# A change to a kernel

A Trainium2 kernel in raw Bass. Each change is traced through the code before it is run; then its result is given, and at the end why.

## The inputs

From the reference program:

~~~python
kernel_name = 'mk_audio_tower_d1_tok_audfeat512_r4_60b278'
~~~

The reference program's inputs, by name, type and shape:

~~~text
x: float32 [64, 750, 2]
L0_tok_W: float32 [256, 128]
L0_tok_b: float32 [128]
L0_tok_gamma: float32 [128]
L0_tok_beta: float32 [128]
L0_attn_W_ih: float32 [512, 128]
L0_attn_W_hh: float32 [512, 128]
L0_attn_b_ih: float32 [512]
L0_attn_b_hh: float32 [512]
L0_ffn_gw1: float32 [128, 64]
L0_ffn_gb1: float32 [64]
L0_ffn_gw2: float32 [64, 8]
L0_ffn_gb2: float32 [8]
L0_ffn_we1: float32 [8, 128, 256]
L0_ffn_be1: float32 [8, 256]
L0_ffn_we2: float32 [8, 256, 128]
L0_ffn_be2: float32 [8, 128]
~~~

## The kernel

This version passes the check below. Parts that the changes do not touch are left out, as marked.

~~~python
from contextlib import ExitStack
import concourse.bass as bass
from concourse import mybir
F32 = mybir.dt.float32
F16 = mybir.dt.float16
U32 = mybir.dt.uint32
ALU = mybir.AluOpType
ACT = mybir.ActivationFunctionType
AX = mybir.AxisListType
P = 128
D = 128
B = 64
STRIDE = 128
PATCHES = 10
CHUNKS = PATCHES + 1
TILES = PATCHES * B // P
NE = 8
HC = 2
G4 = 4
TOK_EPS = 1e-3
LN_EPS = 1e-5
GH = 64
W1 = GH + NE * HC * P
PARTS = 4
PART_ENDS = [0] + [GH + (k + 1) * (W1 - GH) // PARTS for k in range(PARTS)]
HALF1 = PART_ENDS[PARTS // 2]
A_X, A_W = 0, 3 * B
A_COLS = A_W + 2 * D
C_ID, C_BE1, C_IOTA, C_GB1, C_GW2, C_BIH, C_BHH, C_WIH = 0, 128, 144, 152, 153, 161, 165, 169
C_COLS = C_WIH + G4 * D
X_WHH = (CHUNKS - 3) * B
X_COLS = X_WHH + G4 * D
R_BE2, R_TOKB, R_LSTMB = 0, 128, 256
R_COLS = R_LSTMB + G4 * D
EXP1 = float(1 << 23)
HH_TO, HH_BACK = 203 * EXP1, 51 * EXP1
# ... lines 37 to 39 left out
LOADS = ["first", "rows", "affine", "cols", "xrest", "we1a", "we1b", "we2a", "we2b"]
FRONT = (
# ... lines 42 to 46 left out
PER_TILE = (
# ... lines 48 to 51 left out
    + ["hs_turned", "h_added", "ln_stats", "ln_mean", "ln_var", "ln_rstd", "xf_ready", "xf_turned", "xf_hi", "xf_lo"]
    + ["z_done", "z_ready", "logits_done", "top_found", "top_index", "neg_max", "tanh_logits",
       "one_minus", "one_minus_inv", "exps", "exp_sum", "exp_sum_inv", "gap", "gap_tanh", "weight1", "weight2",
       "index_f", "part1", "part2", "comb", "comb_turned", "combT_ready", "bias_done", "acc_begun"]
    + [f"mm1_{e}" for e in range(NE)] + [f"gelu_{e}" for e in range(NE)]
    + [f"mm2_{e}" for e in range(NE)] + [f"acc_{e}" for e in range(NE)]
)
def audio_tower(nc, first, rows, affine, cols, xrest, we1, we2, out):
    with ExitStack() as ctx:
        def sb(name, shape, dt=F32):
            return ctx.enter_context(nc.sbuf_tensor(name, shape, dt))
        def bank(name):
            return ctx.enter_context(nc.psum_tensor(name, [P, 512], F32))
        def sem(name):
            return ctx.enter_context(nc.semaphore(name))
# ... lines 67 to 75 left out
        we1_hi = sb("we1_hi", [P, W1], F16)
        we1_lo = sb("we1_lo", [P, W1], F16)
# ... lines 78 to 87 left out
        res = sb("res", [P, TILES, D])
        centred = sb("centred", [P, TILES, D])
        xn = sb("xn", [P, TILES, D])
        xnT = sb("xnT", [P, TILES, P])
# ... lines 92 to 95 left out
        xg = sb("xg", [P, TILES, 2, G4, B])
        bias = sb("bias", [P, G4])
        cell = [sb(f"cell{p}", [P, 5, B]) for p in (0, 1)]
        pre = sb("pre", [P, G4, B])
        fi = sb("fi", [P, 2, B])
        tanhc = sb("tanhc", [P, B])
        h2 = sb("h2", [P, 2, B])
        h_hi = sb("h_hi", [P, 2, B], F16)
        h_lo = sb("h_lo", [P, 2, B], F16)
        lnbn = sb("lnbn", [P, 6])
        lnmv = sb("lnmv", [P, 2])
        lnve = sb("lnve", [P, 1])
        lnrs = sb("lnrs", [P, 1])
        xf = sb("xf", [P, D])
        xf_hi = sb("xf_hi", [P, P], F16)
        xf_lo = sb("xf_lo", [P, P], F16)
        zT = sb("zT", [GH + 1, P])
        top = sb("top", [P, NE])
        top_i = sb("top_i", [P, NE], U32)
        top_f = sb("top_f", [P, 2])
        nmax = sb("nmax", [P, 1])
        th = sb("th", [P, NE])
        den = sb("den", [P, NE])
        rden = sb("rden", [P, NE])
        ex = sb("ex", [P, NE])
        esum = sb("esum", [P, 1])
        rsum = sb("rsum", [P, 1])
# ... lines 123 to 125 left out
        tw2 = sb("tw2", [P, 1])
        cp1 = sb("cp1", [P, NE])
        cp2 = sb("cp2", [P, NE])
        comb = sb("comb", [P, NE])
        combT = sb("combT", [NE, P])
        hidT = [sb(f"hidT{k}", [P, HC, P]) for k in range(4)]
        hid_ps = [bank("hid0"), bank("hid1")]
        y_ps = [bank("y0"), bank("y1")]
        gate_ps = bank("gate_ps")
        turn_ps = bank("turn_ps")
        lg_ps = bank("lg_ps")
        cb_ps = bank("cb_ps")
# ... lines 138 to 140 left out
        F = {n: sem(f"f_{n}") for n in FRONT}
        S = {n: sem(n) for n in PER_TILE}
        stored = sem("stored")
        ident = cols_sb[:, C_ID:C_ID + P]
        iota = cols_sb[:, C_IOTA:C_IOTA + NE]
# ... lines 146 to 148 left out
        up_w1 = scale_w1[:, 1:2].bitcast(F32)
# ... lines 150 to 174 left out
        def _(pool):
# ... lines 176 to 182 left out
            def rstd_of(t, ln):
                pool.wait_ge(S[f"ve_{ln}"], t + 1)
                nc.gpsimd.tensor_tensor(rstd[:, t:t + 1], ve[:, t:t + 1], neg_half[:], ALU.pow
                                        ).then_inc(S[f"rstd_{ln}"], 1)
            def ln_rstd(t):
                pool.wait_ge(S["ln_var"], t + 1)
                nc.gpsimd.tensor_tensor(lnrs[:], lnve[:], neg_half[:, 0:1], ALU.pow).then_inc(S["ln_rstd"], 1)
            def add_bias(t):
                pool.wait_ge(S["xg"], t + 1)
                nc.gpsimd.tensor_tensor(xg[:, t], xg[:, t], bias[:].unsqueeze(1).unsqueeze(3).to_broadcast([P, 2, G4, B]),
                                        ALU.add).then_inc(S["biased"], 1)
            rstd_of(0, "a")
            rstd_of(0, "b")
            pool.wait_ge(load["cols"], 16)
            nc.gpsimd.tensor_tensor(bias[:], cols_sb[:, C_BIH:C_BIH + G4], cols_sb[:, C_BHH:C_BHH + G4], ALU.add
                                    ).then_inc(F["bias_sum"], 1)
            pool.wait_ge(F["bias_sum"], 1)
            nc.gpsimd.tensor_scalar(bias[:, 1:], bias[:, 1:], 0.5, None, ALU.mult).then_inc(F["bias_half"], 1)
            pool.wait_ge(F["bias_half"], 1)
            for t, ln in ((1, "a"), (1, "b"), (2, "a"), (2, "b"), (3, "a")):
                rstd_of(t, ln)
            ln_rstd(0)
            rstd_of(3, "b")
            rstd_of(4, "a")
            rstd_of(4, "b")
            add_bias(2)
            add_bias(3)
            add_bias(4)
            for t in range(1, TILES):
                ln_rstd(t)
        @block.tensor
        def _(pe):
            def chunks(t, k):
                c = (2 * t + k) * B
                return first_sb[:, c:c + 2 * B] if c < 2 * B else xrest_sb[:, c - 3 * B:c - B]
# ... lines 218 to 228 left out
            def warm(n):
                for _ in range(n):
                    pe.matmul(lg_ps[:, 384:512], idle[:], idle[:], start=True, stop=True)
# ... lines 232 to 235 left out
            def turn_xn(t):
                pe.wait_ge(S["xn"], t + 1)
                if t >= 1:
                    pe.wait_ge(S["xnT"], t)
                pe.transpose(turn_ps[:, 0:P], xn[:, t, :], ident).then_inc(S["turned"], 1)
            def gate_inputs(t):
                pe.wait_ge(S["xnT"], t + 1)
                for g in range(G4):
                    mm = pe.matmul(by_gate(pre_ps[t], g), wih_sb[:, g * D:(g + 1) * D], xnT[:, t, :],
                                   start=t >= 2 and g == 0, stop=True, skip_group_check=True)
                mm.then_inc(S["pre"], 1)
# ... lines 247 to 258 left out
            def turn_h(t):
                pe.wait_ge(S["h_ready1"], t + 1)
                if t >= 1:
                    pe.wait_ge(S["xf_lo"], t)
                pe.transpose(turn_ps[:, 0:P], h2[:].rearrange("q s b -> q (s b)"), ident).then_inc(S["hs_turned"], 1)
            def turn_xf(t):
                pe.wait_ge(S["xf_ready"], t + 1)
                pe.transpose(turn_ps[:, P:2 * P], xf[:], ident).then_inc(S["xf_turned"], 1)
            def three(dst, c0, c1):
                pe.matmul(dst, we1_hi[:, c0:c1], xf_hi[:], start=True, stop=False)
                pe.matmul(dst, we1_hi[:, c0:c1], xf_lo[:], start=False, stop=False)
                return pe.matmul(dst, we1_lo[:, c0:c1], xf_hi[:], start=False, stop=True)
            def split_part(k):
                pe.wait_ge(F["w1_hi"], k + 1)
                pe.wait_ge(F["w1_lo"], k + 1)
            def gate_hidden(t):
                pe.wait_ge(S["xf_hi"], t + 1)
                pe.wait_ge(S["xf_lo"], t + 1)
                if t == 0:
                    split_part(0)
                if t >= 1:
                    pe.wait_ge(S["top_index"], t)
                three(lg_ps[0:GH, 0:P], 0, GH).then_inc(S["z_done"], 1)
            def gate_logits(t):
                pe.wait_ge(S["z_ready"], t + 1)
                pe.matmul(lg_ps[:, P:P + NE], zT[:], cols_sb[0:GH + 1, C_GW2:C_GW2 + NE], start=True, stop=True
                          ).then_inc(S["logits_done"], 1)
            def turn_comb(t):
                pe.wait_ge(S["comb"], t + 1)
                if t >= 1:
                    pe.wait_ge(S["acc_begun"], t)
                pe.transpose(cb_ps[0:NE, 0:P], comb[:], ident).then_inc(S["comb_turned"], 1)
            def expert_bias(t):
                pe.wait_ge(S["combT_ready"], t + 1)
                pe.matmul(cb_ps[:, P:2 * P], combT[:], rows_sb[:, R_BE2:R_BE2 + D], start=True, stop=True
                          ).then_inc(S["bias_done"], 1)
            def mm1(t, e):
                if e >= 2:
                    pe.wait_ge(S[f"gelu_{e - 2}"], t + 1)
                elif t >= 1:
                    pe.wait_ge(S[f"gelu_{NE - 2 + e}"], t)
                if t == 0 and e % 2 == 0:
                    split_part(e // 2)
                for j in range(HC):
                    c = GH + (HC * e + j) * P
                    mm = three(hid_ps[e % 2][:, j * P:(j + 1) * P], c, c + P)
                mm.then_inc(S[f"mm1_{e}"], 1)
            def mm2(t, e):
                pe.wait_ge(S[f"gelu_{e}"], t + 1)
                if e % 2 == 0 and e >= 4:
                    pe.wait_ge(S[f"acc_{e - 3}"], t + 1)
                elif e % 2 == 0 and t >= 1:
                    pe.wait_ge(S[f"acc_{NE - 3 + e}"], t)
                for j in range(HC):
                    mm = pe.matmul(y_ps[e // 2 % 2][:, (e % 2) * D:(e % 2 + 1) * D], hidT[e % 4][:, j, :],
                                   we2_sb[:, e, j, :], start=j == 0, stop=j == 1)
                mm.then_inc(S[f"mm2_{e}"], 1)
# ... lines 316 to 348 left out
            gate_inputs(2)
            warm(WARM[4])
            pe.wait_ge(S["xnT"], 3)
            turn_h(0)
            recur(1, 0)
            warm(WARM[5])
            turn_xf(0)
            warm(WARM[6])
            for n in ("we2a", "we2b"):
                pe.wait_ge(load[n], 16)
            def tile(t, lstm, begin_next):
                gate_hidden(t)
                mm1(t, 0)
                mm1(t, 1)
                if t == 0:
                    turn_xn(3)
                    gate_inputs(3)
                gate_logits(t)
                mm2(t, 0)
                mm1(t, 2)
                mm2(t, 1)
                if lstm:
                    recur(t + 1, 1)
                mm1(t, 3)
                if t == 0:
                    turn_xn(4)
                    gate_inputs(4)
                    pe.wait_ge(S["xg"], 4)
                mm2(t, 2)
                mm1(t, 4)
                if t == 0:
                    pe.wait_ge(S["xg"], 5)
                turn_comb(t)
                mm2(t, 3)
                mm1(t, 5)
                expert_bias(t)
                mm2(t, 4)
                if lstm:
                    turn_h(t + 1)
                mm1(t, 6)
                mm2(t, 5)
                mm1(t, 7)
                mm2(t, 6)
                if begin_next:
                    recur(t + 2, 0)
                mm2(t, 7)
                if lstm:
                    turn_xf(t + 1)
            for t in range(TILES):
                tile(t, t < TILES - 1, t < TILES - 2)
        @block.scalar
        def _(act):
            act.wait_ge(F["neg_half"], 1)
            nc.scalar.activation(tgap[:], neg_half[:], ACT.Gelu).then_inc(F["table"], 1)
            def xnT_copy(t):
                act.wait_ge(S["turned"], t + 1)
                nc.scalar.copy(xnT[:, t, :], turn_ps[:, 0:P]).then_inc(S["xnT"], 1)
            def xg_copy(t):
                act.wait_ge(S["pre"], t + 1)
                nc.scalar.copy(xg[:, t].rearrange("q s g b -> q (s g b)"), pre_ps[t][:]).then_inc(S["xg"], 1)
            def gates(t, p, src, ready, n):
                act.wait_ge(ready, n)
                if t >= 1 or p == 1:
                    act.wait_ge(S[f"h_ready{1 - p}"], t + p)
                nc.scalar.activation(cell[p][:, 1:5, :], src, ACT.Tanh).then_inc(S[f"gates_ready{p}"], 1)
            def tanh_cell(t, p):
                act.wait_ge(S[f"cell_ready{p}"], t + 1)
                if t >= 1 or p == 1:
                    act.wait_ge(S[f"h_ready{1 - p}"], t + p)
                nc.scalar.activation(tanhc[:], cell[1 - p][:, 0, :], ACT.Tanh, scale=0.5
                                     ).then_inc(S[f"tanhc_ready{p}"], 1)
# ... lines 420 to 436 left out
            def w1_high(k):
                c0, c1 = PART_ENDS[k:k + 2]
                if k == 0:
                    act.wait_ge(F["w1_scale"], 1)
                nc.scalar.activation(we1_hi[:, c0:c1], we1_sb[:, c0:c1], ACT.Copy, scale=down_w1
                                     ).then_inc(F["w1_hi"], 1)
# ... lines 443 to 454 left out
            w1_high(1)
            def xf_high(t):
                act.wait_ge(S["xf_turned"], t + 1)
                if t >= 1:
                    act.wait_ge(S[f"mm1_{NE - 1}"], t)
                nc.scalar.activation(xf_hi[:], turn_ps[:, P:2 * P], ACT.Copy, scale=up_w1).then_inc(S["xf_hi"], 1)
            def gelu(t, e):
                act.wait_ge(S[f"mm1_{e}"], t + 1)
                if e >= 4:
                    act.wait_ge(S[f"mm2_{e - 4}"], t + 1)
                elif t >= 1:
                    act.wait_ge(S[f"mm2_{e + 4}"], t)
                for j in range(HC):
                    c = C_BE1 + HC * e + j
                    a = nc.scalar.activation(hidT[e % 4][:, j, :], hid_ps[e % 2][:, j * P:(j + 1) * P], ACT.Gelu,
                                             bias=cols_sb[:, c:c + 1], scale=W1_BACK)
                a.then_inc(S[f"gelu_{e}"], 1)
            def z(t):
                act.wait_ge(S["z_done"], t + 1)
                if t >= 1:
                    act.wait_ge(S["logits_done"], t)
                nc.scalar.activation(zT[0:GH, :], lg_ps[0:GH, 0:P], ACT.Relu, bias=cols_sb[0:GH, C_GB1:C_GB1 + 1],
                                     scale=W1_BACK).then_inc(S["z_ready"], 1)
            def tanh_logits(t):
                act.wait_ge(S["neg_max"], t + 1)
                nc.scalar.activation(th[:], top[:], ACT.Tanh, bias=nmax[:], scale=0.5).then_inc(S["tanh_logits"], 1)
            def tanh_gap(t):
                act.wait_ge(S["gap"], t + 1)
                nc.scalar.activation(tgap[:], ngap[:], ACT.Tanh, scale=-0.5).then_inc(S["gap_tanh"], 1)
            def combT_copy(t):
                act.wait_ge(S["comb_turned"], t + 1)
                if t >= 1:
                    act.wait_ge(S["bias_done"], t)
                nc.scalar.copy(combT[:], cb_ps[0:NE, 0:P]).then_inc(S["combT_ready"], 1)
            def tile(t, lstm):
                if lstm:
                    gates(t + 1, 0, pre[:], S["pre_ready0"], t + 1)
                z(t)
                if lstm:
                    tanh_cell(t + 1, 0)
                gelu(t, 0)
                gelu(t, 1)
                if t == 0:
                    xnT_copy(3)
                    xg_copy(3)
                tanh_logits(t)
                gelu(t, 2)
                tanh_gap(t)
                if lstm:
                    gates(t + 1, 1, pre[:], S["pre_ready1"], t + 2)
                gelu(t, 3)
                if lstm:
                    tanh_cell(t + 1, 1)
                if t == 0:
                    xnT_copy(4)
                    xg_copy(4)
                gelu(t, 4)
                combT_copy(t)
                gelu(t, 5)
                gelu(t, 6)
                gelu(t, 7)
                if lstm:
                    xf_high(t + 1)
            xf_high(0)
            w1_high(2)
            w1_high(3)
            for t in range(TILES):
                tile(t, t < TILES - 1)
        @block.vector
        def _(dve):
            def once(ins, name):
                ins.then_inc(F[name], 1)
                dve.wait_ge(F[name], 1)
            def step(ins, name, t):
                ins.then_inc(S[name], 1)
                dve.wait_ge(S[name], t + 1)
            def centre_scale(dst, src, mean, rs):
                return nc.vector.tensor_scalar(dst, src, mean, rs, ALU.subtract, ALU.mult)
            def cell_update(t, p):
                dve.wait_ge(S[f"gates_ready{p}"], t + 1)
                step(nc.vector.scalar_tensor_tensor(fi[:], cell[p][:, 2:4, :], 1.0, cell[p][:, 0:2, :],
                                                    ALU.add, ALU.mult), f"fi_ready{p}", t)
                nc.vector.scalar_tensor_tensor(cell[1 - p][:, 0, :], fi[:, 0, :], 0.5, fi[:, 1, :],
                                               ALU.mult, ALU.add).then_inc(S[f"cell_ready{p}"], 1)
            def hidden(t, p):
                dve.wait_ge(S[f"tanhc_ready{p}"], t + 1)
                if t >= 1:
                    dve.wait_ge(S[f"rec_done{1 - p}"], t)
                    dve.wait_ge(S["hs_turned"], t)
                o = cell[p][:, 4, :]
                nc.vector.scalar_tensor_tensor(h_hi[:, p, :], o, 1.0, tanhc[:], ALU.add, ALU.mult
                                               ).then_inc(S[f"h_hi{p}"], 1)
                nc.vector.scalar_tensor_tensor(h2[:, p, :], o, 1.0, tanhc[:], ALU.add, ALU.mult
                                               ).then_inc(S[f"h_ready{p}"], 1)
                dve.wait_ge(S[f"h_hi{p}"], t + 1)
                dve.wait_ge(S[f"h_ready{p}"], t + 1)
                nc.vector.tensor_tensor(h_lo[:, p, :], h2[:, p, :], h_hi[:, p, :], ALU.subtract
                                        ).then_inc(S[f"h_lo{p}"], 1)
            def add_pre(t, p):
                if t >= 2 and p == 0:
                    dve.wait_ge(S["biased"], t - 1)
# ... lines 556 to 585 left out
                    named(nc.vector.scalar_tensor_tensor(row, centred[:, t, :], rs, beta, ALU.mult, ALU.add), "res")
# ... lines 587 to 598 left out
            def fronts(*stages):
                for t, stage in stages:
                    front(t, stage)
# ... lines 602 to 615 left out
            last.then_inc(F["hh_lo"], 1)
            fronts((1, 7))
            dve.wait_ge(F["cell_zero"], 1)
            cell_update(0, 0)
            fronts((2, 3))
            hidden(0, 0)
            fronts((2, 4), (2, 5), (2, 6))
# ... lines 623 to 630 left out
            for k, (sign, bits) in enumerate(((-1.0, (127 + W1_UP) * EXP1), (1.0, 127 * EXP1))):
                last = nc.vector.tensor_scalar(scale_w1[:, k:k + 1], v_w1[:, 2:3], sign, bits, ALU.mult, ALU.add)
            once(last, "w1_scale")
            cell_update(0, 1)
            fronts((3, 1), (3, 2))
            hidden(0, 1)
            def w1_low(k):
                c0, c1 = PART_ENDS[k:k + 2]
                dve.wait_ge(F["w1_hi"], k + 1)
                nc.vector.scalar_tensor_tensor(we1_lo[:, c0:c1], we1_sb[:, c0:c1], down_w1, we1_hi[:, c0:c1],
                                               ALU.mult, ALU.subtract).then_inc(F["w1_lo"], 1)
            def ln_first(t):
                dve.wait_ge(S["hs_turned"], t + 1)
                step(nc.vector.scalar_tensor_tensor(res[:, t, :], turn_ps[:, 0:P], 0.5, res[:, t, :],
                                                    ALU.mult, ALU.add), "h_added", t)
                step(nc.vector.bn_stats(lnbn[:], res[:, t, :]), "ln_stats", t)
                step(nc.vector.bn_aggr(lnmv[:], lnbn[:]), "ln_mean", t)
                nc.vector.tensor_scalar(lnve[:], lnmv[:, 1:2], LN_EPS, None, ALU.add).then_inc(S["ln_var"], 1)
            def ln_last(t):
                dve.wait_ge(S["ln_rstd"], t + 1)
                if t >= 1:
                    dve.wait_ge(S["xf_turned"], t)
                centre_scale(xf[:], res[:, t, :], lnmv[:, 0:1], lnrs[:]).then_inc(S["xf_ready"], 1)
            def xf_low(t):
                dve.wait_ge(S["xf_hi"], t + 1)
                nc.vector.scalar_tensor_tensor(xf_lo[:], turn_ps[:, P:2 * P], up_w1, xf_hi[:], ALU.mult, ALU.subtract
                                               ).then_inc(S["xf_lo"], 1)
            def top_two(t):
                dve.wait_ge(S["logits_done"], t + 1)
                step(nc.vector.max(top[:], lg_ps[:, P:P + NE]), "top_found", t)
                nc.vector.tensor_scalar(nmax[:], top[:, 0:1], -0.5, None, ALU.mult).then_inc(S["neg_max"], 1)
                nc.vector.max_index(top_i[:], top[:], lg_ps[:, P:P + NE]).then_inc(S["top_index"], 1)
            def softmax_gap(t):
                dve.wait_ge(S["tanh_logits"], t + 1)
                step(nc.vector.tensor_scalar(den[:], th[:], -1.0, 1.0, ALU.mult, ALU.add), "one_minus", t)
                step(nc.vector.reciprocal(rden[:], den[:]), "one_minus_inv", t)
                step(nc.vector.scalar_tensor_tensor(ex[:], th[:], 1.0, rden[:], ALU.add, ALU.mult), "exps", t)
                step(nc.vector.tensor_reduce(esum[:], ex[:], AX.X, ALU.add), "exp_sum", t)
                step(nc.vector.reciprocal(rsum[:], esum[:]), "exp_sum_inv", t)
                nc.vector.scalar_tensor_tensor(ngap[:], ex[:, 1:2], -1.0, rsum[:], ALU.add, ALU.mult
                                               ).then_inc(S["gap"], 1)
                dve.wait_ge(S["top_index"], t + 1)
                nc.vector.tensor_copy(top_f[:], top_i[:, 0:2]).then_inc(S["index_f"], 1)
            def combine_weights(t):
                dve.wait_ge(S["gap_tanh"], t + 1)
                nc.vector.tensor_scalar(tw1[:], tgap[:], 0.5, 0.5, ALU.mult, ALU.add).then_inc(S["weight1"], 1)
                nc.vector.tensor_scalar(tw2[:], tgap[:], -0.5, 0.5, ALU.mult, ALU.add).then_inc(S["weight2"], 1)
                dve.wait_ge(S["weight1"], t + 1)
                dve.wait_ge(S["index_f"], t + 1)
                nc.vector.tensor_scalar(cp1[:], iota, top_f[:, 0:1], tw1[:], ALU.is_equal, ALU.mult
                                        ).then_inc(S["part1"], 1)
                dve.wait_ge(S["weight2"], t + 1)
                step(nc.vector.tensor_scalar(cp2[:], iota, top_f[:, 1:2], tw2[:], ALU.is_equal, ALU.mult),
                     "part2", t)
                dve.wait_ge(S["part1"], t + 1)
                if t >= 1:
                    dve.wait_ge(S[f"acc_{NE - 1}"], t)
                step(nc.vector.tensor_tensor(comb[:], cp1[:], cp2[:], ALU.add), "comb", t)
            def acc_begin(t):
                dve.wait_ge(S["bias_done"], t + 1)
                step(nc.vector.tensor_tensor(res[:, t, :], res[:, t, :], cb_ps[:, P:2 * P], ALU.add),
                     "acc_begun", t)
            def accumulate(t, b):
                dve.wait_ge(S[f"mm2_{2 * b + 1}"], t + 1)
                for e in (2 * b, 2 * b + 1):
                    step(nc.vector.scalar_tensor_tensor(res[:, t, :], y_ps[b % 2][:, (e % 2) * D:(e % 2 + 1) * D],
                                                        comb[:, e:e + 1], res[:, t, :], ALU.mult, ALU.add),
                         f"acc_{e}", t)
            def tile(t, lstm, begin_next):
                if t >= 1:
                    xf_low(t)
                if lstm:
                    cell_update(t + 1, 0)
                    hidden(t + 1, 0)
                top_two(t)
                softmax_gap(t)
                if lstm:
                    add_pre(t + 1, 1)
                combine_weights(t)
                if lstm:
                    cell_update(t + 1, 1)
                    hidden(t + 1, 1)
                acc_begin(t)
                accumulate(t, 0)
                accumulate(t, 1)
                if lstm:
                    ln_first(t + 1)
                accumulate(t, 2)
                if lstm:
                    ln_last(t + 1)
                if begin_next:
                    add_pre(t + 2, 0)
                accumulate(t, 3)
            ln_first(0)
            w1_low(0)
            ln_last(0)
            add_pre(1, 0)
            w1_low(1)
            xf_low(0)
            fronts((3, 3), (3, 4), (4, 0), (3, 5), (4, 1), (3, 6), (4, 2), (3, 7), (4, 3), (4, 4), (4, 5))
            w1_low(2)
            fronts((4, 6))
            w1_low(3)
            fronts((4, 7))
            for t in range(TILES):
                tile(t, t < TILES - 1, t < TILES - 2)
WARM = (24, 20, 10, 10, 10, 10, 10)
def kernel(x, L0_tok_W, L0_tok_b, L0_tok_gamma, L0_tok_beta, L0_attn_W_ih, L0_attn_W_hh, L0_attn_b_ih,
           L0_attn_b_hh, L0_ffn_gw1, L0_ffn_gb1, L0_ffn_gw2, L0_ffn_gb2, L0_ffn_we1, L0_ffn_be1, L0_ffn_we2,
# ... lines 740 to 778 left out
    args = [nc.dram_tensor(n, a.shape, F32, kind="ExternalInput").ap() for n, a in arrays.items()]
    out = nc.dram_tensor("out", (B, PATCHES, D), F32, kind="ExternalOutput").ap()
# ... lines 781 to 784 left out
~~~

## The check

Each version is built for the chip and then run in the instruction-level simulator with its race detector on. The run must end, and the outputs must be finite and agree with the reference within bounds. A version can fail by a data race, a semaphore race, a deadlock, NaN or inf, wrong values, a read of memory that it has not written, or a refusal by the build. The simulator fills memory that was never written with NaN and refuses most reads of bytes that still belong to an earlier tile. The race detector takes semaphore waits and drains, with what follows from them, as order. Queue order serves between TensorE's matmuls and transposes, except in the row-tile case below; on another engine it does not order a compute instruction's write after an earlier compute instruction's read, whatever the distance. It also counts as data races, when nothing orders them, two engines on one PSUM bank and 32-partition quadrant, reads included; two matmuls from different row tiles of one tiling mode into one bank and quadrant; and two Pool instructions in which different Q7 cores both read or both write the same 16 partitions, the cores being counted from each operand's start partition. A wait on an engine's compute instruction covers its earlier compute instructions. Most reads of SBUF or PSUM bytes last written under another tensor's name are refused, padding included.

## Change 1, to the kernel above

~~~diff
--- before.py
+++ after.py
@@ -52,7 +52,7 @@
     + ["hs_turned", "h_added", "ln_stats", "ln_mean", "ln_var", "ln_rstd", "xf_ready", "xf_turned", "xf_hi", "xf_lo"]
     + ["z_done", "z_ready", "logits_done", "top_found", "top_index", "neg_max", "tanh_logits",
        "one_minus", "one_minus_inv", "exps", "exp_sum", "exp_sum_inv", "gap", "gap_tanh", "weight1", "weight2",
-       "index_f", "part1", "part2", "comb", "comb_turned", "combT_ready", "bias_done", "acc_begun"]
+       "index_f", "part1", "part2", "comb", "comb_turned", "combT_ready", "bias_done", "bias_added"]
     + [f"mm1_{e}" for e in range(NE)] + [f"gelu_{e}" for e in range(NE)]
     + [f"mm2_{e}" for e in range(NE)] + [f"acc_{e}" for e in range(NE)]
 )
@@ -107,8 +107,8 @@
         lnve = sb("lnve", [P, 1])
         lnrs = sb("lnrs", [P, 1])
         xf = sb("xf", [P, D])
-        xf_hi = sb("xf_hi", [P, P], F16)
-        xf_lo = sb("xf_lo", [P, P], F16)
+        xf_hi = sb("xf_hi", [P, 2, P], F16)
+        xf_lo = sb("xf_lo", [P, 2, P], F16)
         zT = sb("zT", [GH + 1, P])
         top = sb("top", [P, NE])
         top_i = sb("top_i", [P, NE], U32)
@@ -126,7 +126,7 @@
         tw2 = sb("tw2", [P, 1])
         cp1 = sb("cp1", [P, NE])
         cp2 = sb("cp2", [P, NE])
-        comb = sb("comb", [P, NE])
+        comb = sb("comb", [P, 2, NE])
         combT = sb("combT", [NE, P])
         hidT = [sb(f"hidT{k}", [P, HC, P]) for k in range(4)]
         hid_ps = [bank("hid0"), bank("hid1")]
@@ -191,6 +191,13 @@
                 pool.wait_ge(S["xg"], t + 1)
                 nc.gpsimd.tensor_tensor(xg[:, t], xg[:, t], bias[:].unsqueeze(1).unsqueeze(3).to_broadcast([P, 2, G4, B]),
                                         ALU.add).then_inc(S["biased"], 1)
+            def hidden_low(t, p):
+                pool.wait_ge(S[f"h_hi{p}"], t + 1)
+                pool.wait_ge(S[f"h_ready{p}"], t + 1)
+                if t >= 1:
+                    pool.wait_ge(S[f"rec_done{1 - p}"], t)
+                nc.gpsimd.tensor_tensor(h_lo[:, p, :], h2[:, p, :], h_hi[:, p, :], ALU.subtract
+                                        ).then_inc(S[f"h_lo{p}"], 1)
             rstd_of(0, "a")
             rstd_of(0, "b")
             pool.wait_ge(load["cols"], 16)
@@ -199,17 +206,28 @@
             pool.wait_ge(F["bias_sum"], 1)
             nc.gpsimd.tensor_scalar(bias[:, 1:], bias[:, 1:], 0.5, None, ALU.mult).then_inc(F["bias_half"], 1)
             pool.wait_ge(F["bias_half"], 1)
-            for t, ln in ((1, "a"), (1, "b"), (2, "a"), (2, "b"), (3, "a")):
-                rstd_of(t, ln)
+            rstd_of(1, "a")
+            rstd_of(1, "b")
+            rstd_of(2, "a")
+            hidden_low(0, 0)
+            rstd_of(2, "b")
+            rstd_of(3, "a")
+            hidden_low(0, 1)
             ln_rstd(0)
+            hidden_low(1, 0)
             rstd_of(3, "b")
             rstd_of(4, "a")
+            add_bias(2)
+            hidden_low(1, 1)
             rstd_of(4, "b")
-            add_bias(2)
-            add_bias(3)
-            add_bias(4)
-            for t in range(1, TILES):
-                ln_rstd(t)
+            for t in range(TILES - 1):
+                if t < 2:
+                    add_bias(3 + t)
+                if t + 2 < TILES:
+                    hidden_low(t + 2, 0)
+                ln_rstd(t + 1)
+                if t + 2 < TILES:
+                    hidden_low(t + 2, 1)
         @block.tensor
         def _(pe):
             def chunks(t, k):
@@ -264,10 +282,10 @@
             def turn_xf(t):
                 pe.wait_ge(S["xf_ready"], t + 1)
                 pe.transpose(turn_ps[:, P:2 * P], xf[:], ident).then_inc(S["xf_turned"], 1)
-            def three(dst, c0, c1):
-                pe.matmul(dst, we1_hi[:, c0:c1], xf_hi[:], start=True, stop=False)
-                pe.matmul(dst, we1_hi[:, c0:c1], xf_lo[:], start=False, stop=False)
-                return pe.matmul(dst, we1_lo[:, c0:c1], xf_hi[:], start=False, stop=True)
+            def three(dst, c0, c1, t):
+                pe.matmul(dst, we1_hi[:, c0:c1], xf_hi[:, t % 2], start=True, stop=False)
+                pe.matmul(dst, we1_hi[:, c0:c1], xf_lo[:, t % 2], start=False, stop=False)
+                return pe.matmul(dst, we1_lo[:, c0:c1], xf_hi[:, t % 2], start=False, stop=True)
             def split_part(k):
                 pe.wait_ge(F["w1_hi"], k + 1)
                 pe.wait_ge(F["w1_lo"], k + 1)
@@ -278,7 +296,7 @@
                     split_part(0)
                 if t >= 1:
                     pe.wait_ge(S["top_index"], t)
-                three(lg_ps[0:GH, 0:P], 0, GH).then_inc(S["z_done"], 1)
+                three(lg_ps[0:GH, 0:P], 0, GH, t).then_inc(S["z_done"], 1)
             def gate_logits(t):
                 pe.wait_ge(S["z_ready"], t + 1)
                 pe.matmul(lg_ps[:, P:P + NE], zT[:], cols_sb[0:GH + 1, C_GW2:C_GW2 + NE], start=True, stop=True
@@ -286,8 +304,8 @@
             def turn_comb(t):
                 pe.wait_ge(S["comb"], t + 1)
                 if t >= 1:
-                    pe.wait_ge(S["acc_begun"], t)
-                pe.transpose(cb_ps[0:NE, 0:P], comb[:], ident).then_inc(S["comb_turned"], 1)
+                    pe.wait_ge(S["bias_added"], t)
+                pe.transpose(cb_ps[0:NE, 0:P], comb[:, t % 2], ident).then_inc(S["comb_turned"], 1)
             def expert_bias(t):
                 pe.wait_ge(S["combT_ready"], t + 1)
                 pe.matmul(cb_ps[:, P:2 * P], combT[:], rows_sb[:, R_BE2:R_BE2 + D], start=True, stop=True
@@ -301,7 +319,7 @@
                     split_part(e // 2)
                 for j in range(HC):
                     c = GH + (HC * e + j) * P
-                    mm = three(hid_ps[e % 2][:, j * P:(j + 1) * P], c, c + P)
+                    mm = three(hid_ps[e % 2][:, j * P:(j + 1) * P], c, c + P, t)
                 mm.then_inc(S[f"mm1_{e}"], 1)
             def mm2(t, e):
                 pe.wait_ge(S[f"gelu_{e}"], t + 1)
@@ -349,53 +367,56 @@
             gate_inputs(2)
             warm(WARM[4])
             pe.wait_ge(S["xnT"], 3)
+            recur(1, 0)
             turn_h(0)
-            recur(1, 0)
             warm(WARM[5])
             turn_xf(0)
+            recur(1, 1)
+            gate_hidden(0)
+            turn_xn(3)
+            gate_inputs(3)
+            gate_logits(0)
+            turn_xn(4)
+            gate_inputs(4)
             warm(WARM[6])
             for n in ("we2a", "we2b"):
                 pe.wait_ge(load[n], 16)
-            def tile(t, lstm, begin_next):
-                gate_hidden(t)
+            pe.wait_ge(S["xg"], 3)
+            def iteration(t):
+                if t + 2 < TILES:
+                    recur(t + 2, 0)
+                if t + 1 < TILES:
+                    turn_h(t + 1)
                 mm1(t, 0)
                 mm1(t, 1)
-                if t == 0:
-                    turn_xn(3)
-                    gate_inputs(3)
-                gate_logits(t)
                 mm2(t, 0)
                 mm1(t, 2)
                 mm2(t, 1)
-                if lstm:
-                    recur(t + 1, 1)
                 mm1(t, 3)
                 if t == 0:
-                    turn_xn(4)
-                    gate_inputs(4)
-                    pe.wait_ge(S["xg"], 4)
+                    pe.wait_ge(S["xg"], TILES)
+                turn_comb(t)
+                if t + 2 < TILES:
+                    recur(t + 2, 1)
                 mm2(t, 2)
+                if t + 1 < TILES:
+                    turn_xf(t + 1)
                 mm1(t, 4)
-                if t == 0:
-                    pe.wait_ge(S["xg"], 5)
-                turn_comb(t)
+                expert_bias(t)
                 mm2(t, 3)
+                if t + 1 < TILES:
+                    gate_hidden(t + 1)
                 mm1(t, 5)
-                expert_bias(t)
                 mm2(t, 4)
-                if lstm:
-                    turn_h(t + 1)
+                if t + 1 < TILES:
+                    gate_logits(t + 1)
                 mm1(t, 6)
                 mm2(t, 5)
                 mm1(t, 7)
                 mm2(t, 6)
-                if begin_next:
-                    recur(t + 2, 0)
                 mm2(t, 7)
-                if lstm:
-                    turn_xf(t + 1)
             for t in range(TILES):
-                tile(t, t < TILES - 1, t < TILES - 2)
+                iteration(t)
         @block.scalar
         def _(act):
             act.wait_ge(F["neg_half"], 1)
@@ -455,9 +476,9 @@
             w1_high(1)
             def xf_high(t):
                 act.wait_ge(S["xf_turned"], t + 1)
-                if t >= 1:
-                    act.wait_ge(S[f"mm1_{NE - 1}"], t)
-                nc.scalar.activation(xf_hi[:], turn_ps[:, P:2 * P], ACT.Copy, scale=up_w1).then_inc(S["xf_hi"], 1)
+                if t >= 2:
+                    act.wait_ge(S[f"mm1_{NE - 1}"], t - 1)
+                nc.scalar.activation(xf_hi[:, t % 2], turn_ps[:, P:2 * P], ACT.Copy, scale=up_w1).then_inc(S["xf_hi"], 1)
             def gelu(t, e):
                 act.wait_ge(S[f"mm1_{e}"], t + 1)
                 if e >= 4:
@@ -486,40 +507,49 @@
                 if t >= 1:
                     act.wait_ge(S["bias_done"], t)
                 nc.scalar.copy(combT[:], cb_ps[0:NE, 0:P]).then_inc(S["combT_ready"], 1)
-            def tile(t, lstm):
-                if lstm:
-                    gates(t + 1, 0, pre[:], S["pre_ready0"], t + 1)
-                z(t)
-                if lstm:
-                    tanh_cell(t + 1, 0)
+            gates(1, 0, pre[:], S["pre_ready0"], 1)
+            w1_high(2)
+            tanh_cell(1, 0)
+            w1_high(3)
+            xf_high(0)
+            gates(1, 1, pre[:], S["pre_ready1"], 2)
+            z(0)
+            xnT_copy(3)
+            tanh_cell(1, 1)
+            xg_copy(3)
+            xnT_copy(4)
+            xg_copy(4)
+            tanh_logits(0)
+            tanh_gap(0)
+            def iteration(t):
+                lstm, after = t + 2 < TILES, t + 1 < TILES
+                if lstm:
+                    gates(t + 2, 0, pre[:], S["pre_ready0"], t + 2)
                 gelu(t, 0)
                 gelu(t, 1)
-                if t == 0:
-                    xnT_copy(3)
-                    xg_copy(3)
-                tanh_logits(t)
+                if lstm:
+                    tanh_cell(t + 2, 0)
                 gelu(t, 2)
-                tanh_gap(t)
-                if lstm:
-                    gates(t + 1, 1, pre[:], S["pre_ready1"], t + 2)
                 gelu(t, 3)
-                if lstm:
-                    tanh_cell(t + 1, 1)
-                if t == 0:
-                    xnT_copy(4)
-                    xg_copy(4)
+                combT_copy(t)
+                if lstm:
+                    gates(t + 2, 1, pre[:], S["pre_ready1"], t + 3)
+                if after:
+                    xf_high(t + 1)
                 gelu(t, 4)
-                combT_copy(t)
+                if lstm:
+                    tanh_cell(t + 2, 1)
+                if after:
+                    z(t + 1)
                 gelu(t, 5)
                 gelu(t, 6)
+                if after:
+                    tanh_logits(t + 1)
                 gelu(t, 7)
-                if lstm:
-                    xf_high(t + 1)
-            xf_high(0)
-            w1_high(2)
-            w1_high(3)
+                if after:
+                    tanh_gap(t + 1)
             for t in range(TILES):
-                tile(t, t < TILES - 1)
+                iteration(t)
         @block.vector
         def _(dve):
             def once(ins, name):
@@ -530,26 +560,25 @@
                 dve.wait_ge(S[name], t + 1)
             def centre_scale(dst, src, mean, rs):
                 return nc.vector.tensor_scalar(dst, src, mean, rs, ALU.subtract, ALU.mult)
-            def cell_update(t, p):
+            def forget_input(t, p):
                 dve.wait_ge(S[f"gates_ready{p}"], t + 1)
-                step(nc.vector.scalar_tensor_tensor(fi[:], cell[p][:, 2:4, :], 1.0, cell[p][:, 0:2, :],
-                                                    ALU.add, ALU.mult), f"fi_ready{p}", t)
+                nc.vector.scalar_tensor_tensor(fi[:], cell[p][:, 2:4, :], 1.0, cell[p][:, 0:2, :],
+                                               ALU.add, ALU.mult).then_inc(S[f"fi_ready{p}"], 1)
+            def new_cell(t, p):
+                dve.wait_ge(S[f"fi_ready{p}"], t + 1)
                 nc.vector.scalar_tensor_tensor(cell[1 - p][:, 0, :], fi[:, 0, :], 0.5, fi[:, 1, :],
                                                ALU.mult, ALU.add).then_inc(S[f"cell_ready{p}"], 1)
             def hidden(t, p):
                 dve.wait_ge(S[f"tanhc_ready{p}"], t + 1)
                 if t >= 1:
                     dve.wait_ge(S[f"rec_done{1 - p}"], t)
+                    dve.wait_ge(S[f"h_lo{p}"], t)
                     dve.wait_ge(S["hs_turned"], t)
                 o = cell[p][:, 4, :]
                 nc.vector.scalar_tensor_tensor(h_hi[:, p, :], o, 1.0, tanhc[:], ALU.add, ALU.mult
                                                ).then_inc(S[f"h_hi{p}"], 1)
                 nc.vector.scalar_tensor_tensor(h2[:, p, :], o, 1.0, tanhc[:], ALU.add, ALU.mult
                                                ).then_inc(S[f"h_ready{p}"], 1)
-                dve.wait_ge(S[f"h_hi{p}"], t + 1)
-                dve.wait_ge(S[f"h_ready{p}"], t + 1)
-                nc.vector.tensor_tensor(h_lo[:, p, :], h2[:, p, :], h_hi[:, p, :], ALU.subtract
-                                        ).then_inc(S[f"h_lo{p}"], 1)
             def add_pre(t, p):
                 if t >= 2 and p == 0:
                     dve.wait_ge(S["biased"], t - 1)
@@ -616,7 +645,8 @@
             last.then_inc(F["hh_lo"], 1)
             fronts((1, 7))
             dve.wait_ge(F["cell_zero"], 1)
-            cell_update(0, 0)
+            forget_input(0, 0)
+            new_cell(0, 0)
             fronts((2, 3))
             hidden(0, 0)
             fronts((2, 4), (2, 5), (2, 6))
@@ -631,7 +661,8 @@
             for k, (sign, bits) in enumerate(((-1.0, (127 + W1_UP) * EXP1), (1.0, 127 * EXP1))):
                 last = nc.vector.tensor_scalar(scale_w1[:, k:k + 1], v_w1[:, 2:3], sign, bits, ALU.mult, ALU.add)
             once(last, "w1_scale")
-            cell_update(0, 1)
+            forget_input(0, 1)
+            new_cell(0, 1)
             fronts((3, 1), (3, 2))
             hidden(0, 1)
             def w1_low(k):
@@ -639,101 +670,182 @@
                 dve.wait_ge(F["w1_hi"], k + 1)
                 nc.vector.scalar_tensor_tensor(we1_lo[:, c0:c1], we1_sb[:, c0:c1], down_w1, we1_hi[:, c0:c1],
                                                ALU.mult, ALU.subtract).then_inc(F["w1_lo"], 1)
-            def ln_first(t):
+            def add_h(t):
                 dve.wait_ge(S["hs_turned"], t + 1)
-                step(nc.vector.scalar_tensor_tensor(res[:, t, :], turn_ps[:, 0:P], 0.5, res[:, t, :],
-                                                    ALU.mult, ALU.add), "h_added", t)
-                step(nc.vector.bn_stats(lnbn[:], res[:, t, :]), "ln_stats", t)
-                step(nc.vector.bn_aggr(lnmv[:], lnbn[:]), "ln_mean", t)
+                nc.vector.scalar_tensor_tensor(res[:, t, :], turn_ps[:, 0:P], 0.5, res[:, t, :], ALU.mult, ALU.add
+                                               ).then_inc(S["h_added"], 1)
+            def ln_moments(t):
+                dve.wait_ge(S["h_added"], t + 1)
+                nc.vector.bn_stats(lnbn[:], res[:, t, :]).then_inc(S["ln_stats"], 1)
+            def ln_mean(t):
+                dve.wait_ge(S["ln_stats"], t + 1)
+                nc.vector.bn_aggr(lnmv[:], lnbn[:]).then_inc(S["ln_mean"], 1)
+            def ln_var(t):
+                dve.wait_ge(S["ln_mean"], t + 1)
                 nc.vector.tensor_scalar(lnve[:], lnmv[:, 1:2], LN_EPS, None, ALU.add).then_inc(S["ln_var"], 1)
-            def ln_last(t):
+            def ln_out(t):
                 dve.wait_ge(S["ln_rstd"], t + 1)
                 if t >= 1:
                     dve.wait_ge(S["xf_turned"], t)
                 centre_scale(xf[:], res[:, t, :], lnmv[:, 0:1], lnrs[:]).then_inc(S["xf_ready"], 1)
             def xf_low(t):
                 dve.wait_ge(S["xf_hi"], t + 1)
-                nc.vector.scalar_tensor_tensor(xf_lo[:], turn_ps[:, P:2 * P], up_w1, xf_hi[:], ALU.mult, ALU.subtract
-                                               ).then_inc(S["xf_lo"], 1)
-            def top_two(t):
+                if t >= 2:
+                    dve.wait_ge(S[f"mm1_{NE - 1}"], t - 1)
+                nc.vector.scalar_tensor_tensor(xf_lo[:, t % 2], turn_ps[:, P:2 * P], up_w1, xf_hi[:, t % 2],
+                                               ALU.mult, ALU.subtract).then_inc(S["xf_lo"], 1)
+            def top_sort(t):
                 dve.wait_ge(S["logits_done"], t + 1)
-                step(nc.vector.max(top[:], lg_ps[:, P:P + NE]), "top_found", t)
+                nc.vector.max(top[:], lg_ps[:, P:P + NE]).then_inc(S["top_found"], 1)
+            def top_where(t):
+                dve.wait_ge(S["top_found"], t + 1)
                 nc.vector.tensor_scalar(nmax[:], top[:, 0:1], -0.5, None, ALU.mult).then_inc(S["neg_max"], 1)
                 nc.vector.max_index(top_i[:], top[:], lg_ps[:, P:P + NE]).then_inc(S["top_index"], 1)
-            def softmax_gap(t):
+            def softmax_1(t):
                 dve.wait_ge(S["tanh_logits"], t + 1)
-                step(nc.vector.tensor_scalar(den[:], th[:], -1.0, 1.0, ALU.mult, ALU.add), "one_minus", t)
-                step(nc.vector.reciprocal(rden[:], den[:]), "one_minus_inv", t)
-                step(nc.vector.scalar_tensor_tensor(ex[:], th[:], 1.0, rden[:], ALU.add, ALU.mult), "exps", t)
-                step(nc.vector.tensor_reduce(esum[:], ex[:], AX.X, ALU.add), "exp_sum", t)
-                step(nc.vector.reciprocal(rsum[:], esum[:]), "exp_sum_inv", t)
+                nc.vector.tensor_scalar(den[:], th[:], -1.0, 1.0, ALU.mult, ALU.add).then_inc(S["one_minus"], 1)
+            def softmax_2(t):
+                dve.wait_ge(S["one_minus"], t + 1)
+                nc.vector.reciprocal(rden[:], den[:]).then_inc(S["one_minus_inv"], 1)
+            def softmax_3(t):
+                dve.wait_ge(S["one_minus_inv"], t + 1)
+                nc.vector.scalar_tensor_tensor(ex[:], th[:], 1.0, rden[:], ALU.add, ALU.mult).then_inc(S["exps"], 1)
+            def softmax_4(t):
+                dve.wait_ge(S["exps"], t + 1)
+                nc.vector.tensor_reduce(esum[:], ex[:], AX.X, ALU.add).then_inc(S["exp_sum"], 1)
+            def softmax_5(t):
+                dve.wait_ge(S["exp_sum"], t + 1)
+                nc.vector.reciprocal(rsum[:], esum[:]).then_inc(S["exp_sum_inv"], 1)
+            def softmax_6(t):
+                dve.wait_ge(S["exp_sum_inv"], t + 1)
                 nc.vector.scalar_tensor_tensor(ngap[:], ex[:, 1:2], -1.0, rsum[:], ALU.add, ALU.mult
                                                ).then_inc(S["gap"], 1)
                 dve.wait_ge(S["top_index"], t + 1)
                 nc.vector.tensor_copy(top_f[:], top_i[:, 0:2]).then_inc(S["index_f"], 1)
-            def combine_weights(t):
+            def combine_1(t):
                 dve.wait_ge(S["gap_tanh"], t + 1)
                 nc.vector.tensor_scalar(tw1[:], tgap[:], 0.5, 0.5, ALU.mult, ALU.add).then_inc(S["weight1"], 1)
                 nc.vector.tensor_scalar(tw2[:], tgap[:], -0.5, 0.5, ALU.mult, ALU.add).then_inc(S["weight2"], 1)
+            def combine_2(t):
+                dve.wait_ge(S["index_f"], t + 1)
                 dve.wait_ge(S["weight1"], t + 1)
-                dve.wait_ge(S["index_f"], t + 1)
                 nc.vector.tensor_scalar(cp1[:], iota, top_f[:, 0:1], tw1[:], ALU.is_equal, ALU.mult
                                         ).then_inc(S["part1"], 1)
                 dve.wait_ge(S["weight2"], t + 1)
-                step(nc.vector.tensor_scalar(cp2[:], iota, top_f[:, 1:2], tw2[:], ALU.is_equal, ALU.mult),
-                     "part2", t)
+                nc.vector.tensor_scalar(cp2[:], iota, top_f[:, 1:2], tw2[:], ALU.is_equal, ALU.mult
+                                        ).then_inc(S["part2"], 1)
+            def combine_3(t):
                 dve.wait_ge(S["part1"], t + 1)
-                if t >= 1:
-                    dve.wait_ge(S[f"acc_{NE - 1}"], t)
-                step(nc.vector.tensor_tensor(comb[:], cp1[:], cp2[:], ALU.add), "comb", t)
-            def acc_begin(t):
+                dve.wait_ge(S["part2"], t + 1)
+                if t >= 2:
+                    dve.wait_ge(S[f"acc_{NE - 1}"], t - 1)
+                    dve.wait_ge(S["comb_turned"], t - 1)
+                nc.vector.tensor_tensor(comb[:, t % 2], cp1[:], cp2[:], ALU.add).then_inc(S["comb"], 1)
+            def add_bias(t):
                 dve.wait_ge(S["bias_done"], t + 1)
-                step(nc.vector.tensor_tensor(res[:, t, :], res[:, t, :], cb_ps[:, P:2 * P], ALU.add),
-                     "acc_begun", t)
-            def accumulate(t, b):
-                dve.wait_ge(S[f"mm2_{2 * b + 1}"], t + 1)
-                for e in (2 * b, 2 * b + 1):
-                    step(nc.vector.scalar_tensor_tensor(res[:, t, :], y_ps[b % 2][:, (e % 2) * D:(e % 2 + 1) * D],
-                                                        comb[:, e:e + 1], res[:, t, :], ALU.mult, ALU.add),
-                         f"acc_{e}", t)
-            def tile(t, lstm, begin_next):
-                if t >= 1:
-                    xf_low(t)
-                if lstm:
-                    cell_update(t + 1, 0)
-                    hidden(t + 1, 0)
-                top_two(t)
-                softmax_gap(t)
-                if lstm:
-                    add_pre(t + 1, 1)
-                combine_weights(t)
-                if lstm:
-                    cell_update(t + 1, 1)
-                    hidden(t + 1, 1)
-                acc_begin(t)
+                dve.wait_ge(S["acc_2"], t + 1)
+                nc.vector.tensor_tensor(res[:, t, :], res[:, t, :], cb_ps[:, P:2 * P], ALU.add
+                                        ).then_inc(S["bias_added"], 1)
+            def accumulate(t, e):
+                dve.wait_ge(S[f"mm2_{e | 1}"], t + 1)
+                if e == 3:
+                    dve.wait_ge(S["bias_added"], t + 1)
+                elif e >= 1:
+                    dve.wait_ge(S[f"acc_{e - 1}"], t + 1)
+                else:
+                    dve.wait_ge(S["comb"], t + 1)
+                nc.vector.scalar_tensor_tensor(res[:, t, :], y_ps[e // 2 % 2][:, (e % 2) * D:(e % 2 + 1) * D],
+                                               comb[:, t % 2, e:e + 1], res[:, t, :], ALU.mult, ALU.add
+                                               ).then_inc(S[f"acc_{e}"], 1)
+            add_pre(1, 0)
+            add_h(0)
+            fronts((3, 3))
+            ln_moments(0)
+            fronts((3, 4))
+            ln_mean(0)
+            forget_input(1, 0)
+            ln_var(0)
+            new_cell(1, 0)
+            w1_low(0)
+            ln_out(0)
+            hidden(1, 0)
+            fronts((3, 5), (4, 0), (3, 6), (4, 1))
+            w1_low(1)
+            fronts((4, 2))
+            xf_low(0)
+            add_pre(1, 1)
+            fronts((3, 7), (4, 3))
+            w1_low(2)
+            forget_input(1, 1)
+            fronts((4, 4))
+            new_cell(1, 1)
+            fronts((4, 5), (4, 6))
+            hidden(1, 1)
+            top_sort(0)
+            w1_low(3)
+            top_where(0)
+            fronts((4, 7))
+            for softmax in (softmax_1, softmax_2, softmax_3, softmax_4, softmax_5, softmax_6):
+                softmax(0)
+            def iteration(t):
+                lstm, after = t + 2 < TILES, t + 1 < TILES
+                if lstm:
+                    add_pre(t + 2, 0)
+                if t == 0:
+                    combine_1(0)
+                    combine_2(0)
+                    combine_3(0)
+                if after:
+                    add_h(t + 1)
+                    ln_moments(t + 1)
+                if lstm:
+                    forget_input(t + 2, 0)
+                if after:
+                    ln_mean(t + 1)
+                if lstm:
+                    new_cell(t + 2, 0)
+                if after:
+                    ln_var(t + 1)
+                if lstm:
+                    hidden(t + 2, 0)
                 accumulate(t, 0)
+                if after:
+                    ln_out(t + 1)
                 accumulate(t, 1)
                 if lstm:
-                    ln_first(t + 1)
+                    add_pre(t + 2, 1)
                 accumulate(t, 2)
-                if lstm:
-                    ln_last(t + 1)
-                if begin_next:
-                    add_pre(t + 2, 0)
+                if after:
+                    xf_low(t + 1)
+                if lstm:
+                    forget_input(t + 2, 1)
+                add_bias(t)
+                if lstm:
+                    new_cell(t + 2, 1)
                 accumulate(t, 3)
-            ln_first(0)
-            w1_low(0)
-            ln_last(0)
-            add_pre(1, 0)
-            w1_low(1)
-            xf_low(0)
-            fronts((3, 3), (3, 4), (4, 0), (3, 5), (4, 1), (3, 6), (4, 2), (3, 7), (4, 3), (4, 4), (4, 5))
-            w1_low(2)
-            fronts((4, 6))
-            w1_low(3)
-            fronts((4, 7))
+                if lstm:
+                    hidden(t + 2, 1)
+                accumulate(t, 4)
+                if after:
+                    top_sort(t + 1)
+                accumulate(t, 5)
+                if after:
+                    top_where(t + 1)
+                    softmax_1(t + 1)
+                    softmax_2(t + 1)
+                accumulate(t, 6)
+                if after:
+                    softmax_3(t + 1)
+                    softmax_4(t + 1)
+                    softmax_5(t + 1)
+                accumulate(t, 7)
+                if after:
+                    softmax_6(t + 1)
+                    combine_1(t + 1)
+                    combine_2(t + 1)
+                    combine_3(t + 1)
             for t in range(TILES):
-                tile(t, t < TILES - 1, t < TILES - 2)
+                iteration(t)
 WARM = (24, 20, 10, 10, 10, 10, 10)
 def kernel(x, L0_tok_W, L0_tok_b, L0_tok_gamma, L0_tok_beta, L0_attn_W_ih, L0_attn_W_hh, L0_attn_b_ih,
            L0_attn_b_hh, L0_ffn_gw1, L0_ffn_gb1, L0_ffn_gw2, L0_ffn_gb2, L0_ffn_we1, L0_ffn_be1, L0_ffn_we2,
~~~

### Trace

1. The diff in order.
   - Names: `acc_begun` becomes `bias_added`.
   - Buffers: `xf_hi`, `xf_lo` and `comb` gain a dimension of 2, indexed `t % 2`.
   - Pool: gains `hidden_low` (writes `h_lo`, increments `h_lo{p}`), and its order is interleaved.
   - PE: `three` takes `t`; `gate_hidden`, `gate_logits`, `turn_xf`, `turn_h` and `recur` move one tile ahead. Banks are `lg_ps`, `turn_ps`, `cb_ps`, `y_ps`, `hid_ps`, `gate_ps`.
   - ACT: the same shift, and `xf_high` waits two tiles back.
   - DVE: `step` calls are split into stages with the wait at the consumer; `cell_update` splits in two; `add_bias` moves between `accumulate(t, 2)` and `accumulate(t, 3)`.

2. New operands. `hidden_low` subtracts F16 `h_hi` from F32 `h2` into F16 `h_lo`, all SBUF, so Pool's lack of PSUM access does not matter. `comb[:, t % 2]` is [128, 8] and `xf_hi[:, t % 2]` is [128, 128]. Growth is 256 + 256 + 32 bytes per partition. Legal.

3. Is `h_lo` still ordered? Pool waits `h_hi{p}` and `h_ready{p}` ≥ t+1, and `rec_done{1-p}` ≥ t before overwriting. `hidden` gained `dve.wait_ge(S[f"h_lo{p}"], t)`, so `h_hi` and `h2` are not overwritten under Pool's read. For t=2, p=0 that is `h_lo0` ≥ 2, the increment of `hidden_low(1, 0)`. `turn_h`'s read of `h2` is closed by `hs_turned` ≥ t.

4. The removed `step` in `cell_update`. Can `forget_input(2, 0)` overwrite `fi` under `new_cell(1, 1)`? It waits `gates_ready0` ≥ 3; `gates(2, 0)` waits `h_ready1` ≥ 2, issued by DVE after `new_cell(1, 1)`, and a wait covers earlier instructions. `tanhc` and `cell[p][:, 4, :]` are guarded by the `h_ready` waits in `tanh_cell` and `gates`.

5. Pool order against DVE at the start. Pool runs `rstd_of(3, "a")`, `hidden_low(0, 1)`, `ln_rstd(0)`, `hidden_low(1, 0)`, `rstd_of(3, "b")`. Could `rstd_of(3, "a")` need a front stage behind `add_pre(1, 0)`, which needs `recur(1, 0)`, which needs `h_lo1`? In the passing code `ln_last(0)` preceded `fronts((3, 3)` and needed `ln_rstd(0)`, queued after `rstd_of(3, "a")`; so `ve_a` of tile 3 comes by stage 2, before `hidden(0, 1)`. The stage that waits for `rstd_b` lies in `front`, partly left out; nothing printed puts it before stage 7.

6. Later Pool order. `add_bias(2)` needs `xg` ≥ 3, from the early `gate_inputs(2)`. Loop t=0: `add_bias(3)`, `hidden_low(2, 0)`, `ln_rstd(1)`, `hidden_low(2, 1)`; DVE in iteration 0 gives `ln_var(1)`, `hidden(2, 0)`, then `ln_out(1)`, then `hidden(2, 1)`. t=2 reaches `hidden_low(4, 1)`; t=3 only `ln_rstd(4)`. Counts match TILES = 5.

7. `turn_ps` has three users among the transposes. `turn_xn(3)` now follows `gate_hidden(0)`, which waits `xf_hi` and `xf_lo` ≥ 1, so ACT's and DVE's reads are over. `turn_xn(4)` waits `xnT` ≥ 4, and `gate_inputs(4)` waits `xnT` ≥ 5 before iteration 0's `turn_h(1)`. `turn_xf(t)` waits `xf_ready`, behind `add_h(t)` on DVE. `turn_h(2)` waits `xf_lo` ≥ 2. No conflict.

8. `lg_ps` and `warm(WARM[6])`. The warm matmuls write `lg_ps[:, 384:512]` after `gate_logits(0)`, while `top_sort(0)` and `top_where(0)` read columns 128 to 135 of that bank: a collision unless ordered. Between them stands `turn_xn(4)`, which waits `xn` ≥ 5. DVE issues `fronts((4, 7))` after `top_where(0)`; the stage that writes `xn` is left out, but it is the front's product and stage 7 the last stage, so the wait on `xn` covers `max` and `max_index`. `z(0)` is over because `gate_logits(0)` waited `z_ready`. `gate_hidden(t + 1)` waits `top_index` ≥ t+1. The order rests on the stage of `xn`.

9. Aliased `pre_ps` banks. The old `xg` ≥ 4 wait stood before `mm2(0, 2)` and `xg` ≥ 5 before `turn_comb(0)`; the new code waits `xg` ≥ 5 before both, and `xg` ≥ 3 before the first `mm1`. Nothing writes `y_ps[1]` or `cb_ps` earlier in iteration 0. Covered.

10. The doubled buffers. `xf_high(2)` writes slot 0 after `mm1_7` ≥ 1, that is tile 0's last read; PE order covers `gate_hidden(0)`, and PE's earlier `xf_lo` wait covers `xf_low(0)`'s read of `xf_hi`. `xf_low` has the same wait. `comb` slot 0 at t=2 waits `acc_7` ≥ 1 and `comb_turned` ≥ 1, closing both readers.

11. Router scratch on DVE, where queue order does not order write after read.
    - `top_i` by `index_f`, `top_f` by `part1` and `part2`, `tw1` and `tw2` likewise.
    - `cp1`, `cp2` by `comb` in `accumulate(t, 0)`; `ex`, `rsum` and `ngap` by `gap_tanh`; `den`, `rden`, `esum` by the next softmax wait.
    - `top` by `tanh_logits` and `top_index`, `nmax` by `tanh_logits`; `th` on ACT by `neg_max`, issued after the earlier softmax; `tgap` by `gap`, issued after `combine_1`.
    - `lnmv` and `lnbn`: `add_h(t + 1)` waits `hs_turned`, whose `turn_h` waited `xf_lo`, issued after `ln_out(t)`. Each has a wait.

12. The `res` chain: `acc_0`, `acc_1`, `acc_2`, `bias_added`, `acc_3` onward, each waited by the next. `accumulate(t, 0)` against `ln_out(t)`'s read: `mm2_1` comes after the `xf_lo` wait on PE, hence after `xf_ready`. `mm2(t, 6)` waits `acc_3`, `mm2(t + 1, 0)` waits `acc_5`, `mm2(t + 1, 2)` waits `acc_7`, so the `y_ps` banks are not shared in time.

13. Deadlock over iteration t=1. PE `recur(3, 0)` lets DVE `add_pre(3, 0)` and ACT `gates(3, 0)` go, then `gelu_0`. `turn_comb(1)` needs `combine_3(1)` of iteration 0. `recur(3, 1)` needs `hidden_low(3, 0)`, whose `hidden` precedes `accumulate(1, 0)`. `mm2(1, 3)` precedes `gate_hidden(2)`, which needs `xf_low(2)` behind `accumulate(1, 2)`, which needs `mm2_3`: satisfied. `z(2)` follows `tanh_cell(3, 1)`, whose `new_cell` follows `add_bias(1)`, whose `expert_bias` is earlier on PE. `accumulate(1, 4)` needs `mm2_5`, behind `gate_logits(2)`; that needs `z(2)`, not `top_sort(2)`. `gelu_7` sits behind `tanh_logits(2)`, needing `top_where(2)` after `accumulate(1, 5)`, which needs `mm2_5`, not `mm2_7`. At t=4 the guarded calls drop out. No cycle.

14. Weighing. No certain fault was found. The riskiest new access is `top_where(0)`'s read of `lg_ps` beside `warm(WARM[6])`; `pe.wait_ge(S["xn"], t + 1)` in `turn_xn(4)` closes it if `xn` comes from stage 7. The remaining doubt is the unseen stages of `front`. The forecast is a pass.

Verdict before the run: it passes the check (chance of passing: 81 in 100).

### Result

The version passed the check.

## Why change 1 passed

A near version deadlocked:

~~~text
DeadlockException: Deadlock detected!
simulate(): machine quiescent with 10 timeline(s) still parked — deadlock:
  Core 0: PE waits for DVE, DVE waits for ACT, ACT waits for PE.
  Core 0: PE is stuck at I-346 (EventSemaphore, just before kernel.py:258): xn (Sem144) is 3 and must be >= 4. DVE I-1464 (TensorScalarPtr, kernel.py:564) would add 1, but comes 3 instructions after I-1458, where DVE is stuck; 1 more instruction would add to it.
  Core 0: DVE is stuck at I-1458 (TensorScalarPtr, kernel.py:697): xf_hi (Sem176) is 0 and must be >= 1. ACT I-1042 (Activation, kernel.py:482) would add 1, but comes 3 instructions after I-1037, where ACT is stuck; 4 more instructions would add to it.
[cut]
~~~

From that version to this one:

~~~diff
--- before.py
+++ after.py
@@ -371,10 +371,10 @@
             turn_h(0)
             warm(WARM[5])
-            turn_xn(3)
-            gate_inputs(3)
-            pe.wait_ge(S["xnT"], 4)
             turn_xf(0)
             recur(1, 1)
             gate_hidden(0)
+            turn_xn(3)
+            gate_inputs(3)
+            gate_logits(0)
             turn_xn(4)
             gate_inputs(4)
@@ -383,5 +383,4 @@
                 pe.wait_ge(load[n], 16)
             pe.wait_ge(S["xg"], 3)
-            gate_logits(0)
             def iteration(t):
                 if t + 2 < TILES:
@@ -512,14 +511,15 @@
             w1_high(2)
             tanh_cell(1, 0)
-            xnT_copy(3)
-            xg_copy(3)
             w1_high(3)
             xf_high(0)
             gates(1, 1, pre[:], S["pre_ready1"], 2)
             z(0)
+            xnT_copy(3)
             tanh_cell(1, 1)
+            xg_copy(3)
             xnT_copy(4)
             xg_copy(4)
             tanh_logits(0)
+            tanh_gap(0)
             def iteration(t):
                 lstm, after = t + 2 < TILES, t + 1 < TILES
@@ -531,6 +531,4 @@
                     tanh_cell(t + 2, 0)
                 gelu(t, 2)
-                if t == 0:
-                    tanh_gap(0)
                 gelu(t, 3)
                 combT_copy(t)
~~~

The easiest place to break was the prologue, where PE, ACT and DVE each follow a fixed order. DVE issues `xf_low(0)` before `fronts((3, 7), (4, 3))`, so tile 3's `xn` appears only after `xf_hi` is 1.

The near version put `turn_xn(3)` ahead of `turn_xf(0)` on PE, and `xnT_copy(3)` ahead of `xf_high(0)` on ACT. Its message shows the ring: PE at `xn` 3 of 4, DVE at `xf_hi` 0 of 1, and ACT at I-1037, with `xf_high(0)` (I-1042) 3 instructions later. I-1037 is likely `xnT_copy(3)`: `xg_copy(3)`, `w1_high(3)` and `xf_high(0)` are the three that follow it.

Here PE runs `turn_xf(0)`, `recur(1, 1)`, `gate_hidden(0)`, then `turn_xn(3)`, and ACT runs `xf_high(0)`, then `z(0)`, then `xnT_copy(3)`, so the ring is open.

Two further placements matter; the near version has both the other way, but it stopped before reaching either, so no run shows their effect. `gate_logits(0)` stands before `turn_xn(4)`, because DVE's `top_sort(0)` precedes `fronts((4, 7))`. `tanh_gap(0)` stands before the loop, because `combine_1(0)` precedes `new_cell(2, 0)`, for which ACT's `tanh_cell(2, 0)` waits. The deciding rule, that an engine stuck at a wait never reaches its later increments, is read from the code and the message.

On a chip. No chip run of this version is shown, and a pass in the simulator leaves that open.

The trace in hindsight. The forecast was right. No check in it is false, but step 1's summary is wrong on one point: `turn_h(t + 1)`, `turn_xf(t + 1)` and `recur(t + 2, 0)` already stood in tile t, so they move earlier within the iteration, not one tile ahead. Steps 5 to 8 gave the pass its prologue checks, but the PE, ACT and DVE ring there was not walked: step 13's "No cycle" follows iteration t=1, while the near version stops before the loop. Step 7 quoted the deciding order, `turn_xn(3)` after `gate_hidden(0)`, only for `turn_ps`.

Step 8's doubt about `xn` is settled by the message: the increment to 4 comes after `xf_low(0)`, and `fronts((3, 7))` is tile 3's only remaining stage there. So stage 7 writes `xn`, and `turn_xn(4)` orders the warm matmuls after `top_where(0)`. Steps 5, 9 and 13 leaned on left-out lines (`front`, the bank aliases, `recur`); the pass bears them out in the simulator.

To carry over. When software pipelining moves stages ahead of a loop, walk the one-off prologue across every engine's fixed order as well as a steady iteration. For each wait, list what stands before its increment on the producing engine, and follow that chain back.
